# A change to a kernel

A Trainium2 kernel in raw Bass. Each change is traced through the code before it is run; then its result is given, and at the end why.

## The inputs

From the reference program:

~~~python
kernel_name = 'mk_gnn_preln_d1_gnn_r32_c66ab1'
~~~

The reference program's inputs, by name, type and shape:

~~~text
x: float32 [3125, 128]
src: int32 [53125]
dst: int32 [53125]
edge_attr_10: float32 [53125, 10]
edge_attr_4: float32 [53125, 4]
node_vec1: float32 [3125, 1]
L0_gnn_W_sc0: float32 [32, 32]
L0_gnn_W_sc1: float32 [32, 32]
L0_gnn_W_l10: float32 [32, 32]
L0_gnn_W_l11: float32 [32, 32]
L0_gnn_W_l20: float32 [64, 32]
L0_gnn_W_l21: float32 [64, 32]
L0_gnn_W_fc1: float32 [10, 100]
L0_gnn_W_fc2: float32 [100, 128]
~~~

## The kernel

This version passes the check below. Parts that the changes do not touch are left out, as marked.

~~~python
import math
from contextlib import ExitStack
import concourse.bass as bass
from concourse import mybir
P = 128
NODES, FEAT, MUL = 3125, 128, 32
EDGES, BASIS, HID = 53125, 10, 100
BASIS_ROWS = 32
GROUP = 4
CHUNKS = -(-NODES // P)
NP = CHUNKS * P
TQ = 4
QE = TQ * P
QUADS = -(-EDGES // QE)
BODY = 8
SLOTS = 8
EARLY = 4
TURNS = QUADS // BODY
TILES = QUADS * TQ
LEAD = 3
SLOTS_C = CHUNKS + LEAD
FLUSH_AT = (1, 4)
PAIRS = SLOTS_C // 2
FIRST_PAIR = LEAD // 2
WIN = 42
NK = 4
AHEAD = 7
AGG_CUTS = (0, 27, 53, 79, 91, 99)
LN_EPS = 1e-5
STD_AT = 4
HOT_CUTS = (0, 5, 9, 13, 17, 21, 25)
HOTS = len(HOT_CUTS) - 1
LAST_ORDER = (TQ - 1,) + tuple(range(TQ - 1))
HOT_MAX = max(b - a for a, b in zip(HOT_CUTS, HOT_CUTS[1:]))
WARM = 12
WARM_END = 1
ROUND_UP = 0.51
assert GROUP * BASIS_ROWS == P and BODY == 2 * GROUP and BASIS <= BASIS_ROWS
assert QUADS % BODY == 0 and SLOTS == BODY and EARLY < AHEAD < SLOTS
assert SLOTS_C == 2 * PAIRS and PAIRS > TURNS
assert HOT_CUTS[-1] == CHUNKS and HOTS < BODY - 1
C_SELF = math.sin(math.pi / 8) / math.sqrt(MUL)
C_AGG = (math.cos(math.pi / 8) / math.sqrt(2 * MUL) / math.sqrt(16.0)
         / math.sqrt(HID) / math.sqrt(MUL))
C_DOT = C_AGG / math.sqrt(3.0)
C_FC1 = 1.0 / math.sqrt(BASIS)
LOADS = [(0, 4), (4, 8), (12, 13)]
BATCHES = [(0, 4), (4, 4), (8, 4), (12, 4), (16, 9)]
LOAD_OF = [next(i for i, (c, m) in enumerate(LOADS) if c <= b < c + m) for b, _ in BATCHES]
GROUPS = [(c, min(4, CHUNKS - c)) for c in range(0, CHUNKS, 4)]
COLS = CHUNKS + EARLY * TQ
COL_BATCHES = BATCHES + [(CHUNKS + q * TQ, TQ) for q in range(EARLY)]
COL_GROUPS = GROUPS + [(CHUNKS + q * TQ, TQ) for q in range(EARLY)]
assert (len(GROUPS) - 2) % 3 == 2
BATCH_OF = [next(i for i, (b, m) in enumerate(COL_BATCHES) if b <= c < b + m) for c, _ in COL_GROUPS]
W_IN, W_SELF, W_AGG, W_DOT = 0, 128, 256, 384
W_COLS = W_DOT + 3 * 64
C_IDENT, C_NODE_W = 0, 128
C_FIRST = C_NODE_W + W_SELF
C_IOTA = C_NODE_W + W_COLS
C_DUE = C_IOTA + WIN
C_ATTR = C_DUE + QUADS
C_FC2 = C_ATTR + SLOTS_C
C_NODE = C_FC2 + P
C_COLS = C_NODE + CHUNKS
def edge_conv_program(nc, x, consts, fc1_w, src_idx, src_rows, dst_tiles, dst_quads,
                      edge_at, lengths, y_table, out):
    f32, i32 = mybir.dt.float32, mybir.dt.int32
    ALU = mybir.AluOpType
    ACT = mybir.ActivationFunctionType
    AX = mybir.AxisListType
    ctx = ExitStack()
    with ctx:
        def sb(name, shape, dt=f32):
            return ctx.enter_context(nc.sbuf_tensor(name, shape, dt))
        def pb(name):
            return ctx.enter_context(nc.psum_tensor(name, [P, 512], f32))
        def sem(name):
            return ctx.enter_context(nc.semaphore(name))
        out_sb = sb("out_sb", [P, SLOTS_C, FEAT])
        x_sb = out_sb[:, LEAD:, :]
        c_sb = sb("c_sb", [P, C_COLS])
        w_sb = c_sb[:, C_NODE_W:C_NODE_W + W_COLS]
# ... lines 84 to 94 left out
        rstd = sb("rstd", [P, COLS])
        y_scale = sb("y_scale", [P, COLS])
        xn = sb("xn", [P, CHUNKS, FEAT])
        h_t = sb("h_t", [P, CHUNKS, P])
        y_sb = xn
        src_sb = sb("src_sb", [P, P], i32)
        hot = sb("hot", [P, 2, HOT_MAX * P])
        ones = sb("ones", [P, P])
# ... lines 103 to 113 left out
        diag = sb("diag", [QUADS, 2, QUADS])
# ... lines 115 to 130 left out
        agg_ps = [pb(f"agg_ps{i}") for i in range(2)]
        win_ps = pb("win_ps")
        flush_ps = pb("flush_ps")
        last_ps = [flush_ps, edge_ps[2]]
        rows_ps = win_ps[:, 0:FEAT]
        iota_ps = [a[:, NK * WIN:(NK + 1) * WIN] for a in agg_ps]
        xt_ps, y_ps = edge_ps[0:2], edge_ps[2:4] + agg_ps
        self_ps = [flush_ps, win_ps, agg_ps[1]]
        s_x = [sem(f"s_x{i}") for i in range(len(LOADS))]
        s_first = sem("s_first")
        s_const = sem("s_const")
# ... lines 142 to 146 left out
        s_ea = sem("s_ea")
        s_len = [sem(f"s_len{h}") for h in range(2)]
        s_src = sem("s_src")
        s_ones = sem("s_ones")
        s_zero = sem("s_zero")
        s_chain = sem("s_chain")
        s_diag = sem("s_diag")
        s_win = sem("s_win")
# ... lines 155 to 158 left out
        s_warm = sem("s_warm")
        s_xn = sem("s_xn")
        s_xt = sem("s_xt")
        s_ht = sem("s_ht")
        s_y = sem("s_y")
        s_ysb = sem("s_ysb")
        s_scaled = sem("s_scaled")
        s_early = sem("s_early")
        s_table = sem("s_table")
        s_self = sem("s_self")
        s_skip = sem("s_skip")
        s_wscaled = sem("s_wscaled")
        s_iota = sem("s_iota")
        idx_staged = sem("idx_staged")
# ... lines 173 to 177 left out
        fc1_done = sem("fc1_done")
        silu_done = sem("silu_done")
        fc2_done = sem("fc2_done")
        sel_done = sem("sel_done")
        prod_a_done = sem("prod_a_done")
        prod_b_done = sem("prod_b_done")
        agg_done = sem("agg_done")
# ... lines 185 to 192 left out
        s_blank = sem("s_blank")
# ... lines 194 to 204 left out
        y_early = y_src[:, 0:EARLY, :, :].rearrange("p q t f -> p (q t) f")
        def columns(chunks, c, n):
            if c < CHUNKS:
                return chunks[:, c:c + n, :]
            return y_early[:, c - CHUNKS:c - CHUNKS + n, 0:FEAT]
        y_rows = y_table.rearrange("(c p) f -> p c f", p=P)
        out_rows = out.rearrange("(c p) f -> p c f", p=P)
        def last_pairs(pair):
            return nc.s_assert_within(
                pair, FIRST_PAIR, PAIRS - 1,
                skip_runtime_bounds_check_because="the loop over them ends at PAIRS")
        def clear_agg(engine, part):
            cuts = [c * P // 4 for c in AGG_CUTS] + [SLOTS_C * P]
            where = agg[:, :, cuts[part]:cuts[part + 1]]
            if engine is not nc.scalar:
                engine.memset(where, 0.0).then_inc(s_zero, 1)
            else:
                engine.memzero(where).then_inc(s_zero, 1)
        block = ctx.enter_context(nc.Block())
        @block.sync
        def _(sp):
            def load_x(i):
                c, n = LOADS[i]
                sp.dma_start(x_sb[:, c:c + n, :], x_rows[:, c:c + n, :]).then_inc(s_x[i], 16)
            def load_lengths(half, turn):
                cols = bass.ds((turn * 2 + half) * QE, QE)
                sp.dma_start(len_sb[:, half, :], lengths[:, cols]).then_inc(s_len[half], 16)
            sp.sem_inc(s_out, 16)
            sp.dma_start(idx_sb[:, :], src_idx).then_inc(s_idx, 16)
            load_x(0)
            sp.dma_start(c_sb[:, 0:C_FIRST], consts[:, 0:C_FIRST]).then_inc(s_first, 16)
            load_x(1)
            load_x(2)
            sp.dma_start(c_sb[:, C_FIRST:], consts[:, C_FIRST:]).then_inc(s_const, 16)
            sp.dma_start(dq_sb[:, :], dst_quads).then_inc(s_dq, 16)
            sp.dma_start(dst_sb[:, :], dst_tiles).then_inc(s_dst, 16)
            sp.dma_start(fc1_sb[:, :], fc1_w).then_inc(s_fc, 16)
            for half in range(2):
                load_lengths(half, 0)
            sp.dma_start(ea_sb[:, TILES:, :], edge_at[:, TILES:, :]).then_inc(s_ea_first, 16)
            sp.dma_start(src_sb[:, :], src_rows[:, 0:P]).then_inc(s_src, 16)
            for g, (c, n) in enumerate(GROUPS):
                sp.wait_ge(s_ysb, g + 1)
                sp.dma_start(y_rows[:, c:c + n, :], y_sb[:, c:c + n, :]).then_inc(s_table, 16)
            sp.wait_ge(s_table, 16 * len(GROUPS))
            sp.dma_start(ea_sb[:, 0:TILES, :], edge_at[:, 0:TILES, :]).then_inc(s_ea, 16)
            sp.wait_ge(s_again, 1)
            rounds = nc.sync.value_load(rounds_sb[0:1, 0:1], min_val=1, max_val=NP)
            first = nc.sync.value_load(again[0:1, 0:1], min_val=FIRST_PAIR, max_val=TURNS)
            with nc.sync.Fori(0, rounds) as r:
                with nc.sync.Fori(0, TURNS) as b:
                    turn = r * TURNS + b
                    for half in range(2):
                        sp.wait_ge(fc1_done, turn * BODY + GROUP * (half + 1))
                        load_lengths(half, b + 1)
                    sp.wait_ge(hot_apart, turn * HOTS + HOTS)
                    sp.sem_inc(src_begun, 1)
                    sp.dma_start(src_sb[:, :], src_rows[:, bass.ds((b + 1) * P, P)]).then_inc(s_src, 16)
                    sp.wait_ge(flushed, turn * 2 + 4)
                    sp.wait_ge(s_out, turn * 16 + 16)
                    sp.dma_start(out_rows[:, bass.ds(b * 2, 2), :],
                                 out_sb[:, bass.ds(b * 2, 2), :]).then_inc(s_out, 16)
            stores = rounds * TURNS + 1
            sp.wait_ge(s_out, stores * 16)
            sp.sem_inc(landed, 1)
            with nc.sync.Fori(0, PAIRS - first) as k:
                c = last_pairs(first + k) * 2
                for half in range(2):
                    sp.wait_ge(flushed, (rounds * TURNS + k) * 2 + 3 + half)
                    sp.dma_start(out_rows[:, bass.ds(c + half, 1), :],
                                 out_sb[:, bass.ds(c + half, 1), :]).then_inc(s_out, 16)
                sp.wait_ge(s_out, stores * 16 + k * 32 + 32)
                sp.sem_inc(landed, 1)
# ... lines 278 to 288 left out
            def gather(j, step):
                pool.wait_ge(idx_staged, step + 1)
                pool.wait_ge(y_free, step + 1)
                pool.sem_inc(quads_begun, 1)
                slot = (j + EARLY) % SLOTS
                for t in range(TQ if slot < SLOTS - 1 else TQ - 1):
                    pool.indirect_dma_start(
                        y_src[:, slot, t, 0:FEAT], None, y_table[:, :],
                        bass.IndirectOffsetOnAxis(idx_now[:, slot, t:t + 1], 0),
                    ).then_inc(gathered[slot] if slot < SLOTS - 1 else tile_gathered[t], 16)
# ... lines 299 to 307 left out
        def _(act):
            nc.scalar.preload_act_table(ACT.Sqrt)
            clear_agg(nc.scalar, 2)
            def stage(q_col, slot):
                nc.scalar.copy(idx_now[:, slot, :], idx_sb[:, q_col]).then_inc(idx_staged, 1)
# ... lines 313 to 316 left out
            def centre(g):
                c, n = COL_GROUPS[g]
                act.wait_ge(s_mean, BATCH_OF[g] + 1)
                for k in range(c, c + n):
                    nc.scalar.activation(columns(xn, k, 1), columns(x_sb, k, 1), ACT.Identity,
                                         bias=m_neg[:, k:k + 1], scale=2.0).then_inc(s_xn, 1)
            def relu(g):
                c, n = COL_GROUPS[g]
                act.wait_ge(s_xt, g + 1)
                nc.scalar.activation(columns(h_t, c, n),
                                     xt_ps[g % 2][:, 0:n * P].rearrange("p (n f) -> p n f", f=P),
                                     ACT.Relu).then_inc(s_ht, 1)
            def deviations(c, n, count):
                act.wait_ge(s_var, count)
                nc.scalar.activation(std[:, c:c + n], var[:, c:c + n], ACT.Sqrt).then_inc(s_std, 1)
            def one_hot(g, n):
                act.wait_ge(hot_read, n + 1)
                act.sem_inc(hot_begun, 1)
                lo, hi = HOT_CUTS[g], HOT_CUTS[g + 1]
                for c in range(lo, hi):
                    last = nc.scalar.activation(hot[:, g % 2, (c - lo) * P:(c - lo + 1) * P], src_sb[:, :],
                                                ACT.Abs, bias=node_neg[:, c:c + 1], scale=1.0)
                last.then_inc(hot_apart, 1)
                act.wait_ge(hot_apart, n + 1)
                both = hot[:, g % 2, 0:(hi - lo) * P]
                nc.scalar.activation(both, both, ACT.Relu, bias=1.0, scale=-1.0).then_inc(hot_made, 1)
            for g in range(len(GROUPS)):
                centre(g)
# ... lines 345 to 348 left out
                if g >= 1:
                    relu(g - 1)
            relu(len(GROUPS) - 1)
            for g in range(len(GROUPS), len(COL_GROUPS)):
                if g == len(COL_GROUPS) - 1:
                    act.wait_ge(s_src, 16)
                    one_hot(0, 0)
                centre(g)
                if g == len(COL_GROUPS) - 1:
                    deviations(CHUNKS, EARLY * TQ, 2)
                relu(g)
            def early_rows(q):
                c, n = COL_GROUPS[len(GROUPS) + q]
                act.wait_ge(s_y, len(GROUPS) + q + 1)
                for k in range(n):
                    last = nc.scalar.activation(y_early[:, c + k - CHUNKS, 0:FEAT],
                                                y_ps[(len(GROUPS) + q) % 4][:, k * P:(k + 1) * P],
                                                ACT.Copy, scale=y_scale[:, c + k:c + k + 1])
                last.then_inc(s_early, 1)
            def silu(j):
                nc.scalar.activation(h_sb[:, j % 2, :], edge_ps[j % GROUP][:, :], ACT.Silu,
                                     scale=C_FC1).then_inc(silu_done, 1)
            act.wait_ge(s_scaled, 1)
            for q in range(EARLY):
                early_rows(q)
                if q == EARLY - 2:
                    nc.scalar.preload_act_table(ACT.Silu)
                    act.wait_ge(fc1_done, GROUP)
                    silu(0)
                    silu(1)
            def mapped_rows(turn):
                act.wait_ge(hot_read, turn * HOTS + HOTS + 2)
                nc.scalar.copy(y_src[:, SLOTS - 1, TQ - 1, 0:FEAT], rows_ps).then_inc(rows_mapped, 1)
            act.wait_ge(s_rounds, 1)
            rounds = nc.scalar.value_load(rounds_sb[0:1, 0:1], min_val=1, max_val=NP)
            with nc.scalar.Fori(0, rounds) as r:
                with nc.scalar.Fori(0, TURNS) as b:
                    for j in range(BODY):
                        step = r * QUADS + b * BODY + j
                        act.wait_ge(y_free, step + BODY + AHEAD + 1 - EARLY)
                        stage(bass.ds((b * BODY + j + AHEAD) * TQ, TQ), (j + AHEAD) % SLOTS)
                        if j % GROUP < GROUP - 2:
                            act.wait_ge(fc2_done, step + 2)
                            silu(j + 2)
                        turn = r * TURNS + b
# ... lines 394 to 397 left out
                        if j == BODY - 1:
                            act.wait_ge(s_src, turn * 16 + 32)
                            act.sem_inc(hot_begun, 1)
                            one_hot(0, turn * HOTS + HOTS)
                        if j % GROUP == GROUP - 1:
                            act.wait_ge(fc1_done, step + 1 + GROUP)
                            act.wait_ge(fc2_done, step + 2)
                            silu(j + 1)
                            silu(j + 2)
        @block.vector
        def _(dve):
            links = [0]
            def link(ins):
                links[0] += 1
                ins.then_inc(s_chain, 1)
                dve.wait_ge(s_chain, links[0])
            def statistics(i):
                c, n = COL_BATCHES[i]
                if c < CHUNKS:
                    dve.wait_ge(s_x[LOAD_OF[i]], 16)
                else:
                    dve.wait_ge(gathered[(c - CHUNKS) // TQ], 16 * TQ)
                for k in range(c, c + n):
                    last = nc.vector.bn_stats(stats[:, k, :], columns(x_sb, k, 1).rearrange("p o f -> p (o f)"))
                link(last)
                nc.vector.scalar_tensor_tensor(m_neg[:, c:c + n], stats[:, c:c + n, 1], -1.0,
                                               stats[:, c:c + n, 4], ALU.mult,
                                               ALU.subtract).then_inc(s_mean, 1)
            def variances(c, n):
                cs = slice(c, c + n)
                m0, v0, m1, v1 = (stats[:, cs, k] for k in (1, 2, 4, 5))
                nc.vector.tensor_tensor(v_sum[:, cs], v0, v1, ALU.add)
                link(nc.vector.tensor_tensor(m_diff[:, cs], m0, m1, ALU.subtract))
                nc.vector.tensor_scalar(v_sum[:, cs], v_sum[:, cs], 1.0 / FEAT, LN_EPS, ALU.mult, ALU.add)
                link(nc.vector.scalar_tensor_tensor(m_sq[:, cs], m_diff[:, cs], 0.25, m_diff[:, cs],
                                                    ALU.mult, ALU.mult))
                nc.vector.tensor_tensor(var[:, cs], m_sq[:, cs], v_sum[:, cs], ALU.add).then_inc(s_var, 1)
            def scales(c, n, attr_of, count):
                cs = slice(c, c + n)
                dve.wait_ge(s_std, count)
                link(nc.vector.reciprocal(rstd[:, cs], std[:, cs]))
                link(nc.vector.scalar_tensor_tensor(y_scale[:, cs], rstd[:, cs], 0.5, attr_of,
                                                    ALU.mult, ALU.mult))
            def table(g):
                c, n = COL_GROUPS[g]
                dve.wait_ge(s_y, g + 1)
                nc.vector.tensor_tensor(
                    columns(y_sb, c, n), y_ps[g % 4][:, 0:n * P].rearrange("p (c f) -> p c f", f=FEAT),
                    y_scale[:, c:c + n].unsqueeze(2).to_broadcast([P, n, FEAT]), ALU.mult).then_inc(s_ysb, 1)
            nc.vector.memset(ones[:, :], 1.0).then_inc(s_ones, 1)
            clear_agg(nc.vector, 1)
            dve.sem_inc(y_free, BODY + SLOTS - EARLY)
            dve.sem_inc(summed, 1)
            nb, ng = len(BATCHES), len(GROUPS)
            for i in range(nb):
                statistics(i)
                if i == 0:
                    nc.vector.memset(out_sb[:, 0:LEAD, :], 0.0).then_inc(s_blank, 1)
                    clear_agg(nc.vector, 3)
                if i == 2:
                    clear_agg(nc.vector, 4)
            variances(0, CHUNKS)
            dve.wait_ge(s_const, 16)
            nc.vector.tensor_scalar(w_sb[:, W_SELF:W_AGG], w_sb[:, W_SELF:W_AGG], C_SELF, None,
                                    ALU.mult).then_inc(s_wscaled, 1)
            dve.wait_ge(s_dq, 16)
            nc.vector.tensor_reduce(q_min[:, :], dq_sb[:, :], AX.X, ALU.min)
# ... lines 465 to 472 left out
            for a, ends in enumerate((q_min, q_span)):
                last = nc.vector.tensor_scalar(diag[:, a, :], ident[0:QUADS, 0:QUADS], ends[:, 0:1], None,
                                               ALU.mult)
            last.then_inc(s_diag, 1)
            statistics(nb + 1)
            dve.wait_ge(s_win, 1)
            nc.vector.tensor_scalar(base_row[:, 1:], win_ps[0:1, 0:QUADS], float(LEAD * P - WIN), None,
                                    ALU.add)
# ... lines 481 to 483 left out
            nc.vector.tensor_scalar(rounds_sb[:, :], span_top[:, :], 1.0 / WIN, ROUND_UP,
                                    ALU.mult, ALU.add).then_inc(s_rounds, 1)
            nc.vector.tensor_scalar(one_round[:, :], span_top[:, :], float(WIN), float(TURNS - FIRST_PAIR),
                                    ALU.is_lt, ALU.mult)
# ... lines 488 to 490 left out
            nc.vector.tensor_scalar(again[:, :], complete[:, :], float(FIRST_PAIR), None,
                                    ALU.add).then_inc(s_again, 1)
            statistics(nb + 2)
            dve.wait_ge(s_dst, 16)
# ... lines 495 to 503 left out
            for lo, hi, scale in ((0, 32, C_AGG), (32, 64, C_DOT), (64, 128, C_DOT)):
                last = nc.vector.tensor_scalar(w_sb[lo:hi, W_DOT:], w_sb[lo:hi, W_DOT:], scale, None,
                                               ALU.mult)
            last.then_inc(s_wscaled, 1)
            statistics(nb + 3)
            variances(CHUNKS, EARLY * TQ)
            def build_sel(col, i, places):
                for t in range(TQ):
                    last = nc.vector.scalar_tensor_tensor(
                        sel[:, i, t, :, :],
                        places.unsqueeze(1).to_broadcast([P, NK, WIN]),
                        dst_rel[:, bass.ds(col + t, 1)],
                        ea_sb[:, bass.ds(col + t, 1), :].rearrange("p o k -> p (o k)").unsqueeze(2)
                        .to_broadcast([P, NK, WIN]),
                        ALU.is_equal, ALU.mult)
                last.then_inc(sel_done, 1)
            scales(CHUNKS, EARLY * TQ, y_early[:, :, FEAT], 2)
            dve.sem_inc(s_scaled, 1)
            dve.wait_ge(s_ea_first, 16)
            build_sel(TILES, 0, iota)
            dve.wait_ge(s_rounds, 1)
            dve.wait_ge(s_again, 1)
            rounds = nc.vector.value_load(rounds_sb[0:1, 0:1], min_val=1, max_val=NP)
            for g, (c, n) in enumerate(GROUPS):
                dve.wait_ge(s_self, g + 1)
                ps = self_ps[g % 3]
                for k in range(n):
                    last = nc.vector.scalar_tensor_tensor(
                        x_sb[:, c + k, :], ps[:, k * P:(k + 1) * P], y_scale[:, c + k:c + k + 1],
                        x_sb[:, c + k, :], ALU.mult, ALU.add)
                last.then_inc(s_skip, 1)
                if g == len(GROUPS) - 2:
                    dve.wait_ge(s_skip, g + 1)
                    nc.vector.memset(agg_ps[1][:, 0:NK * WIN], 0.0).then_inc(agg_done, 1)
            dve.wait_ge(s_zero, 6)
            dve.wait_ge(s_ea, 16)
            dve.wait_ge(s_early, EARLY)
            dve.wait_ge(s_skip, len(GROUPS))
            for places in iota_ps:
                last = nc.vector.tensor_copy(places, iota)
            last.then_inc(s_iota, 1)
            dve.wait_ge(s_iota, 1)
            def add_sums(base, i, step):
                dve.wait_ge(agg_done, step + 1)
                dve.wait_ge(summed, step + 1)
                here = agg[:, :, bass.ds(base, WIN)]
                nc.vector.tensor_tensor(
                    here, here, agg_ps[i][:, 0:NK * WIN].rearrange("p (k n) -> p k n", k=NK),
                    ALU.add).then_inc(summed, 1)
            def stage(c, half, n, adds):
                dve.wait_ge(mapped, n)
                dve.wait_ge(summed, adds)
                dve.sem_inc(waits_met, 1)
                nc.vector.tensor_copy(stage_sb[:, :, half, :],
                                      agg[:, :, bass.ds(c * P, P)]).then_inc(staged, 1)
            def clear(c, n):
                dve.wait_ge(staged, n)
                dve.sem_inc(waits_met, 1)
                nc.vector.tensor_copy(agg[:, :, bass.ds(c * P, P)],
                                      blank[:, :, :].to_broadcast([P, NK, P])).then_inc(cleared, 1)
                dve.wait_ge(cleared, n)
            def to_output(c, ps, n, turn):
                dve.wait_ge(mapped, n + 2)
                dve.wait_ge(flushed, n + 1)
                dve.wait_ge(s_out, turn * 16 + 16)
                rows = out_sb[:, bass.ds(c, 1), :].rearrange("p o f -> p (o f)")
                nc.vector.scalar_tensor_tensor(
                    rows, ps[:, 0:P], attr_all[:, bass.ds(c, 1)], rows,
                    ALU.mult, ALU.add).then_inc(flushed, 1)
            dve.sem_inc(mapped, 2)
            dve.sem_inc(flushed, 2)
            dve.wait_ge(s_blank, 2)
            with nc.vector.Fori(0, rounds) as r:
                dve.wait_ge(sel_done, r * QUADS + 1)
                nc.vector.tensor_scalar(dst_rel[:, :], dst_rel[:, :], float(WIN), None,
                                        ALU.subtract).then_inc(moved, 1)
                nc.vector.tensor_copy(base_row[:, 0:1], base_row[:, QUADS:]).then_inc(moved, 1)
                dve.wait_ge(moved, r * 3 + 2)
                nc.vector.tensor_scalar(base_row[:, 1:], base_row[:, 1:], float(WIN), float(SLOTS_C * P - WIN),
                                        ALU.add, ALU.min).then_inc(moved, 1)
                dve.wait_ge(moved, r * 3 + 3)
                dve.sem_inc(waits_met, 1)
                with nc.vector.Fori(0, TURNS) as b:
                    turn = r * TURNS + b
                    for j in range(BODY):
# ... lines 589 to 596 left out
                        if j == BODY - 3:
                            next_base = nc.vector.value_load(base_row[0:1, bass.ds(quad + 2, 1)],
                                                             min_val=0, max_val=SLOTS_C * P - WIN)
                        if j == 0:
                            last_base = nc.vector.value_load(base_row[0:1, QUADS:QUADS + 1],
                                                             min_val=0, max_val=SLOTS_C * P - WIN)
                            first = nc.vector.value_load(again[0:1, 0:1], min_val=FIRST_PAIR, max_val=TURNS)
                        if j < BODY - 1:
                            dve.wait_ge(fc2_done, step + 2)
                            dve.wait_ge(gathered[j], turn * (16 * TQ) + 16 * TQ)
# ... lines 607 to 612 left out
                            nc.vector.tensor_tensor(
                                pr[:, :, 0, 1:4, :], w[:, :, 2:3, :].to_broadcast([P, TQ, 3, MUL]),
                                y[:, :, 1:4, :], ALU.mult).then_inc(prod_a_done, 1)
                            nc.vector.tensor_tensor(
                                pr[:, :, 1, 1:4, :], w[:, :, 3:4, :].to_broadcast([P, TQ, 3, MUL]),
                                y[:, :, 1:4, :], ALU.mult).then_inc(prod_b_done, 1)
                            add_sums(base, 1 - i, step)
                            dve.wait_ge(prod_b_done, step + 1)
                            dve.sem_inc(y_free, 1)
                        else:
                            dve.wait_ge(fc2_done, step + 2)
                            for n, t in enumerate(LAST_ORDER):
# ... lines 625 to 636 left out
                                    pr[:, 1, 1:4, :], w[:, 3:4, :].to_broadcast([P, 3, MUL]), y[:, 1:4, :], ALU.mult)
                                if n < TQ - 1:
                                    second_half.then_inc(tile_done, 1)
                                if n == 1:
                                    add_sums(base, 1 - i, step)
                            first_half.then_inc(prod_a_done, 1)
                            second_half.then_inc(prod_b_done, 1)
                            dve.wait_ge(prod_b_done, step + 1)
                            dve.sem_inc(y_free, 1)
                        build_sel((quad + 1) * TQ, (j + 1) % 2, iota_ps[1 - i])
                        for k, at in enumerate(FLUSH_AT):
                            n = turn * 2 + k + 1
                            if j == at:
                                stage(b * 2 + k, k, n, step + 2)
                                clear(b * 2 + k, n)
                            if j == at + 2:
                                to_output(b * 2 + k, flush_ps, n, turn)
            add_sums(last_base, (QUADS - 1) % 2, rounds * QUADS)
            with nc.vector.Fori(0, PAIRS - first) as k:
                n = (rounds * TURNS + k) * 2 + 1
                c = last_pairs(first + k) * 2
# ... lines 658 to 662 left out
        def _(pe):
# ... lines 664 to 667 left out
            for _ in range(WARM):
                last = nc.tensor.matmul(win_ps[:, 0:P], ones[:, :], ones[:, :], start=True, stop=True)
            last.then_inc(s_warm, 1)
            pe.wait_ge(s_first, 16)
            ng = len(COL_GROUPS)
            def transposes(g):
                c, n = COL_GROUPS[g]
                if g >= 2:
                    pe.wait_ge(s_ht, g - 1)
                for k in range(n):
                    pe.wait_ge(s_xn, c + k + 1)
                    last = nc.tensor.transpose(xt_ps[g % 2][:, k * P:(k + 1) * P],
                                               columns(xn, c + k, 1).rearrange("p o f -> p (o f)"), ident)
                last.then_inc(s_xt, 1)
            def maps(g):
                c, n = COL_GROUPS[g]
                pe.wait_ge(s_ht, g + 1)
                if g >= 4:
                    pe.wait_ge(s_ysb, g - 3)
                for k in range(n):
                    last = nc.tensor.matmul(y_ps[g % 4][:, k * P:(k + 1) * P],
                                            columns(h_t, c + k, 1).rearrange("p o f -> p (o f)"),
                                            w_sb[:, W_IN:W_IN + P], start=True, stop=True)
                last.then_inc(s_y, 1)
            for g in range(len(GROUPS)):
                transposes(g)
                if g:
                    maps(g - 1)
            maps(len(GROUPS) - 1)
            pe.wait_ge(s_diag, 1)
            pe.wait_ge(s_warm, 1)
            nc.tensor.matmul(win_ps[:, 0:2 * QUADS], ones[0:QUADS, :],
                             diag[:, :, :].rearrange("q a n -> q (a n)"),
                             start=True, stop=True).then_inc(s_win, 1)
            def self_maps(g):
                c, n = GROUPS[g]
                if g == 1:
                    pe.wait_ge(s_wscaled, 2)
                if g == 2:
                    pe.wait_ge(s_early, 1)
                if g >= 3:
                    pe.wait_ge(s_skip, g - 2)
                for k in range(n):
                    last = nc.tensor.matmul(self_ps[g % 3][:, k * P:(k + 1) * P], h_t[:, c + k, :],
                                            w_sb[:, W_SELF:W_SELF + P], start=True, stop=True)
                last.then_inc(s_self, 1)
            pe.wait_ge(s_wscaled, 1)
            for g in range(len(GROUPS), ng):
                transposes(g)
                if g >= ng - 2:
                    self_maps(g - (ng - 2))
                maps(g)
            def fc1(half):
                for q in range(GROUP):
                    rows = slice(q * BASIS_ROWS, (q + 1) * BASIS_ROWS)
                    nc.tensor.matmul(edge_ps[q][:, :], fc1_sb[rows, :], len_sb[rows, half, :],
                                     start=True, stop=True).then_inc(fc1_done, 1)
            def fc2(j):
                for t in range(TQ):
                    last = nc.tensor.matmul(edge_ps[j % GROUP][:, t * P:(t + 1) * P],
                                            h_sb[:, j % 2, t * P:(t + 1) * P], fc2_sb[:, :], start=True, stop=True)
                last.then_inc(fc2_done, 1)
# ... lines 730 to 733 left out
            pe.wait_ge(s_fc, 16)
            pe.wait_ge(s_len[0], 16)
            pe.wait_ge(s_ht, ng)
            self_maps(2)
            pe.wait_ge(s_early, EARLY - 1)
            fc1(0)
            for g in range(3, len(GROUPS)):
                self_maps(g)
            pe.wait_ge(s_skip, len(GROUPS))
            pe.wait_ge(s_early, EARLY)
            def linear(half, n, ps, read):
                pe.wait_ge(staged, n)
                pe.wait_ge(flushed, read)
                o = ps[:, 0:P]
                nc.tensor.matmul(o, stage_sb[:, 0, half, :], w_sb[:, W_AGG:W_AGG + P], start=True, stop=False)
                for d in range(3):
                    cols = o.rearrange("p (k u) -> p k u", k=4)[:, 0:d + 2:d + 1, :]
                    wd = w_sb[:, W_DOT + 64 * d:W_DOT + 64 * (d + 1)].rearrange("p (k u) -> p k u", k=2)
                    last = nc.tensor.matmul(cols, stage_sb[:, 1 + d, half, :], wd, start=False, stop=(d == 2))
                last.then_inc(mapped, 1)
            def map_rows(g, turn):
                pe.wait_ge(hot_made, turn * HOTS + g + 1)
                if g == 0:
                    pe.wait_ge(rows_mapped, turn + 1)
                lo, hi = HOT_CUTS[g], HOT_CUTS[g + 1]
                for c in range(lo, hi):
                    last = nc.tensor.matmul(rows_ps, hot[:, g % 2, (c - lo) * P:(c - lo + 1) * P], y_sb[:, c, :],
                                            start=(c == 0), stop=(c == CHUNKS - 1))
                last.then_inc(hot_read, 1)
            with nc.tensor.Fori(0, rounds) as r:
                with nc.tensor.Fori(0, TURNS) as b:
                    for j in range(BODY):
# ... lines 766 to 772 left out
                        if j == GROUP - 1:
                            pe.wait_ge(s_len[1], (r * TURNS + b) * 16 + 16)
                            pe.wait_ge(prod_b_done, step + 1)
                            fc1(1)
                        pe.wait_ge(sel_done, step + 1)
                        if j < BODY - 1:
                            pe.wait_ge(prod_a_done, step + 1)
# ... lines 780 to 787 left out
                        else:
                            turn = r * TURNS + b
                            for n, t in enumerate(LAST_ORDER):
# ... lines 791 to 796 left out
                                last = nc.tensor.matmul(agg_ps[i][:, WIN:NK * WIN], prod[:, i, t, 1, :],
                                                        sel[:, i, t, 1:NK, :].rearrange("p k n -> p (k n)"),
                                                        start=False, stop=(n == TQ - 1), skip_group_check=True)
                        last.then_inc(agg_done, 1)
                        if j == BODY - 1:
                            pe.wait_ge(s_len[0], (r * TURNS + b) * 16 + 32)
                            fc1(0)
                        for k, at in enumerate(FLUSH_AT):
                            if j == at + 1:
                                n = (r * TURNS + b) * 2 + k + 1
                                linear(k, n, flush_ps, n + 1)
            for _ in range(WARM_END):
                last = nc.tensor.matmul(edge_ps[3][:, :], ones[:, :], y_sb[:, 0:4, :].rearrange("p c f -> p (c f)"),
                                        start=True, stop=True)
            last.then_inc(s_warm, 1)
            with nc.tensor.Fori(0, PAIRS - first) as k:
                for half in range(2):
                    n = (rounds * TURNS + k) * 2 + half + 1
                    linear(half, n, last_ps[half], n + 1 - half)
def kernel(x, src, dst, edge_attr_10, edge_attr_4, node_vec1, L0_gnn_W_sc0, L0_gnn_W_sc1,
           L0_gnn_W_l10, L0_gnn_W_l11, L0_gnn_W_l20, L0_gnn_W_l21, L0_gnn_W_fc1, L0_gnn_W_fc2):
    import numpy as np
# ... lines 819 to 821 left out
    def by_direction(a):
        v = a[:, MUL:].reshape(-1, MUL, 3).transpose(0, 2, 1).reshape(-1, 3 * MUL)
        return np.concatenate([a[:, :MUL], v], axis=1)
    def padded(a, rows):
        o = np.zeros((rows,) + a.shape[1:], a.dtype)
        o[:a.shape[0]] = a
        return o
    def blocks(w0, w1):
        o = np.zeros((FEAT, FEAT), f)
        for k, w in enumerate((w0, w1, w1, w1)):
            o[k * MUL:(k + 1) * MUL, k * MUL:(k + 1) * MUL] = w
        return o
# ... lines 834 to 836 left out
    E = QUADS * QE
# ... lines 838 to 856 left out
    def tiles(a, extra):
        t = a.reshape((TILES, P) + a.shape[1:])
        t = t.transpose((1, 0) + tuple(range(2, t.ndim)))
        return np.concatenate([t, t[:, :extra]], axis=1)
# ... lines 861 to 872 left out
        "src_rows": np.broadcast_to(last_tiles, (P, last_tiles.size)),
# ... lines 874 to 880 left out
    args = [nc.dram_tensor(k, a.shape, mybir.dt.from_np(a.dtype), kind="ExternalInput").ap()
            for k, a in arrays.items()]
    y_table = nc.dram_tensor("y_table", (NP, FEAT), mybir.dt.float32, kind="Internal").ap()
    out = nc.dram_tensor("out_dram", (SLOTS_C * P, FEAT), mybir.dt.float32, kind="ExternalOutput").ap()
# ... lines 885 to 889 left out
~~~

## The check

Each version is built for the chip and then run in the instruction-level simulator with its race detector on. The run must end, and the outputs must be finite and agree with the reference within bounds. A version can fail by a data race, a semaphore race, a deadlock, NaN or inf, wrong values, a read of memory that it has not written, or a refusal by the build. The simulator fills memory that was never written with NaN and refuses most reads of bytes that still belong to an earlier tile. The race detector takes semaphore waits and drains, with what follows from them, as order. Queue order serves between TensorE's matmuls and transposes, except in the row-tile case below; on another engine it does not order a compute instruction's write after an earlier compute instruction's read, whatever the distance. It also counts as data races, when nothing orders them, two engines on one PSUM bank and 32-partition quadrant, reads included; two matmuls from different row tiles of one tiling mode into one bank and quadrant; and two Pool instructions in which different Q7 cores both read or both write the same 16 partitions, the cores being counted from each operand's start partition. A wait on an engine's compute instruction covers its earlier compute instructions. Most reads of SBUF or PSUM bytes last written under another tensor's name are refused, padding included.

## Change 1, to the kernel above

~~~diff
--- before.py
+++ after.py
@@ -30,10 +30,12 @@
 STD_AT = 4
 HOT_CUTS = (0, 5, 9, 13, 17, 21, 25)
 HOTS = len(HOT_CUTS) - 1
+SEL_PARTS = (range(0, 2), range(2, 3), range(3, TQ))
 LAST_ORDER = (TQ - 1,) + tuple(range(TQ - 1))
 HOT_MAX = max(b - a for a, b in zip(HOT_CUTS, HOT_CUTS[1:]))
 WARM = 12
 WARM_END = 1
+FILL = 4
 ROUND_UP = 0.51
 assert GROUP * BASIS_ROWS == P and BODY == 2 * GROUP and BASIS <= BASIS_ROWS
 assert QUADS % BODY == 0 and SLOTS == BODY and EARLY < AHEAD < SLOTS
@@ -95,7 +97,9 @@
         rstd = sb("rstd", [P, COLS])
         y_scale = sb("y_scale", [P, COLS])
         xn = sb("xn", [P, CHUNKS, FEAT])
-        h_t = sb("h_t", [P, CHUNKS, P])
+        h_all = sb("h_all", [P, SLOTS_C, P])
+        h_t = h_all[:, LEAD:, :]
+        self_scale = sb("self_scale", [P, SLOTS_C])
         y_sb = xn
         src_sb = sb("src_sb", [P, P], i32)
         hot = sb("hot", [P, 2, HOT_MAX * P])
@@ -135,7 +139,6 @@
         rows_ps = win_ps[:, 0:FEAT]
         iota_ps = [a[:, NK * WIN:(NK + 1) * WIN] for a in agg_ps]
         xt_ps, y_ps = edge_ps[0:2], edge_ps[2:4] + agg_ps
-        self_ps = [flush_ps, win_ps, agg_ps[1]]
         s_x = [sem(f"s_x{i}") for i in range(len(LOADS))]
         s_first = sem("s_first")
         s_const = sem("s_const")
@@ -162,11 +165,10 @@
         s_ht = sem("s_ht")
         s_y = sem("s_y")
         s_ysb = sem("s_ysb")
-        s_scaled = sem("s_scaled")
         s_early = sem("s_early")
         s_table = sem("s_table")
-        s_self = sem("s_self")
-        s_skip = sem("s_skip")
+        s_once = sem("s_once")
+        skipped = sem("skipped")
         s_wscaled = sem("s_wscaled")
         s_iota = sem("s_iota")
         idx_staged = sem("idx_staged")
@@ -238,11 +240,11 @@
             sp.dma_start(c_sb[:, C_FIRST:], consts[:, C_FIRST:]).then_inc(s_const, 16)
             sp.dma_start(dq_sb[:, :], dst_quads).then_inc(s_dq, 16)
             sp.dma_start(dst_sb[:, :], dst_tiles).then_inc(s_dst, 16)
+            sp.dma_start(src_sb[:, :], src_rows[:, 0:P]).then_inc(s_src, 16)
             sp.dma_start(fc1_sb[:, :], fc1_w).then_inc(s_fc, 16)
             for half in range(2):
                 load_lengths(half, 0)
             sp.dma_start(ea_sb[:, TILES:, :], edge_at[:, TILES:, :]).then_inc(s_ea_first, 16)
-            sp.dma_start(src_sb[:, :], src_rows[:, 0:P]).then_inc(s_src, 16)
             for g, (c, n) in enumerate(GROUPS):
                 sp.wait_ge(s_ysb, g + 1)
                 sp.dma_start(y_rows[:, c:c + n, :], y_sb[:, c:c + n, :]).then_inc(s_table, 16)
@@ -349,33 +351,23 @@
                 if g >= 1:
                     relu(g - 1)
             relu(len(GROUPS) - 1)
-            for g in range(len(GROUPS), len(COL_GROUPS)):
-                if g == len(COL_GROUPS) - 1:
-                    act.wait_ge(s_src, 16)
-                    one_hot(0, 0)
+            ng = len(GROUPS)
+            centre(ng)
+            act.wait_ge(s_src, 16)
+            one_hot(0, 0)
+            for g in range(ng + 1, len(COL_GROUPS)):
                 centre(g)
                 if g == len(COL_GROUPS) - 1:
                     deviations(CHUNKS, EARLY * TQ, 2)
-                relu(g)
-            def early_rows(q):
-                c, n = COL_GROUPS[len(GROUPS) + q]
-                act.wait_ge(s_y, len(GROUPS) + q + 1)
-                for k in range(n):
-                    last = nc.scalar.activation(y_early[:, c + k - CHUNKS, 0:FEAT],
-                                                y_ps[(len(GROUPS) + q) % 4][:, k * P:(k + 1) * P],
-                                                ACT.Copy, scale=y_scale[:, c + k:c + k + 1])
-                last.then_inc(s_early, 1)
+                relu(g - 1)
+            nc.scalar.preload_act_table(ACT.Silu)
+            relu(len(COL_GROUPS) - 1)
             def silu(j):
                 nc.scalar.activation(h_sb[:, j % 2, :], edge_ps[j % GROUP][:, :], ACT.Silu,
                                      scale=C_FC1).then_inc(silu_done, 1)
-            act.wait_ge(s_scaled, 1)
-            for q in range(EARLY):
-                early_rows(q)
-                if q == EARLY - 2:
-                    nc.scalar.preload_act_table(ACT.Silu)
-                    act.wait_ge(fc1_done, GROUP)
-                    silu(0)
-                    silu(1)
+            act.wait_ge(fc1_done, GROUP)
+            silu(0)
+            silu(1)
             def mapped_rows(turn):
                 act.wait_ge(hot_read, turn * HOTS + HOTS + 2)
                 nc.scalar.copy(y_src[:, SLOTS - 1, TQ - 1, 0:FEAT], rows_ps).then_inc(rows_mapped, 1)
@@ -453,6 +445,8 @@
                 statistics(i)
                 if i == 0:
                     nc.vector.memset(out_sb[:, 0:LEAD, :], 0.0).then_inc(s_blank, 1)
+                    nc.vector.memset(h_all[:, 0:LEAD, :], 0.0).then_inc(s_blank, 1)
+                    nc.vector.memset(self_scale[:, 0:LEAD], 0.0).then_inc(s_blank, 1)
                     clear_agg(nc.vector, 3)
                 if i == 2:
                     clear_agg(nc.vector, 4)
@@ -507,8 +501,8 @@
             last.then_inc(s_wscaled, 1)
             statistics(nb + 3)
             variances(CHUNKS, EARLY * TQ)
-            def build_sel(col, i, places):
-                for t in range(TQ):
+            def build_sel(col, i, places, part=range(TQ)):
+                for t in part:
                     last = nc.vector.scalar_tensor_tensor(
                         sel[:, i, t, :, :],
                         places.unsqueeze(1).to_broadcast([P, NK, WIN]),
@@ -516,32 +510,30 @@
                         ea_sb[:, bass.ds(col + t, 1), :].rearrange("p o k -> p (o k)").unsqueeze(2)
                         .to_broadcast([P, NK, WIN]),
                         ALU.is_equal, ALU.mult)
-                last.then_inc(sel_done, 1)
-            scales(CHUNKS, EARLY * TQ, y_early[:, :, FEAT], 2)
-            dve.sem_inc(s_scaled, 1)
+                if part[-1] == TQ - 1:
+                    last.then_inc(sel_done, 1)
             dve.wait_ge(s_ea_first, 16)
             build_sel(TILES, 0, iota)
+            nc.vector.tensor_copy(self_scale[:, LEAD:], y_scale[:, 0:CHUNKS]).then_inc(s_blank, 1)
+            scales(CHUNKS, EARLY * TQ, y_early[:, :, FEAT], 2)
             dve.wait_ge(s_rounds, 1)
             dve.wait_ge(s_again, 1)
             rounds = nc.vector.value_load(rounds_sb[0:1, 0:1], min_val=1, max_val=NP)
-            for g, (c, n) in enumerate(GROUPS):
-                dve.wait_ge(s_self, g + 1)
-                ps = self_ps[g % 3]
-                for k in range(n):
-                    last = nc.vector.scalar_tensor_tensor(
-                        x_sb[:, c + k, :], ps[:, k * P:(k + 1) * P], y_scale[:, c + k:c + k + 1],
-                        x_sb[:, c + k, :], ALU.mult, ALU.add)
-                last.then_inc(s_skip, 1)
-                if g == len(GROUPS) - 2:
-                    dve.wait_ge(s_skip, g + 1)
-                    nc.vector.memset(agg_ps[1][:, 0:NK * WIN], 0.0).then_inc(agg_done, 1)
-            dve.wait_ge(s_zero, 6)
-            dve.wait_ge(s_ea, 16)
+            def early_rows(g):
+                c, n = COL_GROUPS[g]
+                dve.wait_ge(s_y, g + 1)
+                nc.vector.tensor_tensor(
+                    columns(y_sb, c, n), y_ps[g % 4][:, 0:n * P].rearrange("p (c f) -> p c f", f=FEAT),
+                    y_scale[:, c:c + n].unsqueeze(2).to_broadcast([P, n, FEAT]), ALU.mult).then_inc(s_early, 1)
+            for g in range(ng, len(COL_GROUPS)):
+                early_rows(g)
             dve.wait_ge(s_early, EARLY)
-            dve.wait_ge(s_skip, len(GROUPS))
+            nc.vector.memset(agg_ps[1][:, 0:NK * WIN], 0.0).then_inc(agg_done, 1)
             for places in iota_ps:
                 last = nc.vector.tensor_copy(places, iota)
             last.then_inc(s_iota, 1)
+            dve.wait_ge(s_zero, 6)
+            dve.wait_ge(s_ea, 16)
             dve.wait_ge(s_iota, 1)
             def add_sums(base, i, step):
                 dve.wait_ge(agg_done, step + 1)
@@ -568,11 +560,15 @@
                 dve.wait_ge(s_out, turn * 16 + 16)
                 rows = out_sb[:, bass.ds(c, 1), :].rearrange("p o f -> p (o f)")
                 nc.vector.scalar_tensor_tensor(
+                    rows, ps[:, P:2 * P], self_scale[:, bass.ds(c, 1)], rows,
+                    ALU.mult, ALU.add).then_inc(skipped, 1)
+                dve.wait_ge(skipped, n)
+                nc.vector.scalar_tensor_tensor(
                     rows, ps[:, 0:P], attr_all[:, bass.ds(c, 1)], rows,
                     ALU.mult, ALU.add).then_inc(flushed, 1)
             dve.sem_inc(mapped, 2)
             dve.sem_inc(flushed, 2)
-            dve.wait_ge(s_blank, 2)
+            dve.wait_ge(s_blank, 5)
             with nc.vector.Fori(0, rounds) as r:
                 dve.wait_ge(sel_done, r * QUADS + 1)
                 nc.vector.tensor_scalar(dst_rel[:, :], dst_rel[:, :], float(WIN), None,
@@ -597,9 +593,10 @@
                         if j == BODY - 3:
                             next_base = nc.vector.value_load(base_row[0:1, bass.ds(quad + 2, 1)],
                                                              min_val=0, max_val=SLOTS_C * P - WIN)
-                        if j == 0:
+                        if j == 2:
                             last_base = nc.vector.value_load(base_row[0:1, QUADS:QUADS + 1],
                                                              min_val=0, max_val=SLOTS_C * P - WIN)
+                        if j == 3:
                             first = nc.vector.value_load(again[0:1, 0:1], min_val=FIRST_PAIR, max_val=TURNS)
                         if j < BODY - 1:
                             dve.wait_ge(fc2_done, step + 2)
@@ -637,13 +634,16 @@
                                     pr[:, 1, 1:4, :], w[:, 3:4, :].to_broadcast([P, 3, MUL]), y[:, 1:4, :], ALU.mult)
                                 if n < TQ - 1:
                                     second_half.then_inc(tile_done, 1)
-                                if n == 1:
+                                if n == 0:
                                     add_sums(base, 1 - i, step)
+                                if n < TQ - 1:
+                                    build_sel((quad + 1) * TQ, 0, iota_ps[1 - i], SEL_PARTS[n])
                             first_half.then_inc(prod_a_done, 1)
                             second_half.then_inc(prod_b_done, 1)
                             dve.wait_ge(prod_b_done, step + 1)
                             dve.sem_inc(y_free, 1)
-                        build_sel((quad + 1) * TQ, (j + 1) % 2, iota_ps[1 - i])
+                        if j < BODY - 1:
+                            build_sel((quad + 1) * TQ, (j + 1) % 2, iota_ps[1 - i])
                         for k, at in enumerate(FLUSH_AT):
                             n = turn * 2 + k + 1
                             if j == at:
@@ -651,6 +651,8 @@
                                 clear(b * 2 + k, n)
                             if j == at + 2:
                                 to_output(b * 2 + k, flush_ps, n, turn)
+                nc.vector.memset(self_scale[:, 0:2 * TURNS], 0.0).then_inc(s_once, 1)
+                dve.wait_ge(s_once, r + 1)
             add_sums(last_base, (QUADS - 1) % 2, rounds * QUADS)
             with nc.vector.Fori(0, PAIRS - first) as k:
                 n = (rounds * TURNS + k) * 2 + 1
@@ -694,29 +696,25 @@
                 if g:
                     maps(g - 1)
             maps(len(GROUPS) - 1)
-            pe.wait_ge(s_diag, 1)
-            pe.wait_ge(s_warm, 1)
-            nc.tensor.matmul(win_ps[:, 0:2 * QUADS], ones[0:QUADS, :],
-                             diag[:, :, :].rearrange("q a n -> q (a n)"),
-                             start=True, stop=True).then_inc(s_win, 1)
-            def self_maps(g):
-                c, n = GROUPS[g]
-                if g == 1:
-                    pe.wait_ge(s_wscaled, 2)
-                if g == 2:
-                    pe.wait_ge(s_early, 1)
-                if g >= 3:
-                    pe.wait_ge(s_skip, g - 2)
-                for k in range(n):
-                    last = nc.tensor.matmul(self_ps[g % 3][:, k * P:(k + 1) * P], h_t[:, c + k, :],
-                                            w_sb[:, W_SELF:W_SELF + P], start=True, stop=True)
-                last.then_inc(s_self, 1)
-            pe.wait_ge(s_wscaled, 1)
-            for g in range(len(GROUPS), ng):
+            def windows():
+                pe.wait_ge(s_diag, 1)
+                pe.wait_ge(s_warm, 1)
+                nc.tensor.matmul(win_ps[:, 0:2 * QUADS], ones[0:QUADS, :],
+                                 diag[:, :, :].rearrange("q a n -> q (a n)"),
+                                 start=True, stop=True).then_inc(s_win, 1)
+            def fill():
+                for _ in range(FILL):
+                    nc.tensor.matmul(flush_ps[:, 0:P], ones[:, :], ones[:, :], start=True, stop=True)
+            fill()
+            transposes(len(GROUPS))
+            windows()
+            for g in range(len(GROUPS) + 1, ng):
+                fill()
                 transposes(g)
-                if g >= ng - 2:
-                    self_maps(g - (ng - 2))
-                maps(g)
+                fill()
+                maps(g - 1)
+            fill()
+            maps(ng - 1)
             def fc1(half):
                 for q in range(GROUP):
                     rows = slice(q * BASIS_ROWS, (q + 1) * BASIS_ROWS)
@@ -734,16 +732,16 @@
             pe.wait_ge(s_fc, 16)
             pe.wait_ge(s_len[0], 16)
             pe.wait_ge(s_ht, ng)
-            self_maps(2)
             pe.wait_ge(s_early, EARLY - 1)
             fc1(0)
-            for g in range(3, len(GROUPS)):
-                self_maps(g)
-            pe.wait_ge(s_skip, len(GROUPS))
+            pe.wait_ge(s_wscaled, 2)
+            pe.wait_ge(s_blank, 4)
             pe.wait_ge(s_early, EARLY)
-            def linear(half, n, ps, read):
+            def linear(half, n, ps, read, c):
                 pe.wait_ge(staged, n)
                 pe.wait_ge(flushed, read)
+                nc.tensor.matmul(ps[:, P:2 * P], h_all[:, bass.ds(c, 1), :].rearrange("p o f -> p (o f)"),
+                                 w_sb[:, W_SELF:W_SELF + P], start=True, stop=True)
                 o = ps[:, 0:P]
                 nc.tensor.matmul(o, stage_sb[:, 0, half, :], w_sb[:, W_AGG:W_AGG + P], start=True, stop=False)
                 for d in range(3):
@@ -804,15 +802,16 @@
                         for k, at in enumerate(FLUSH_AT):
                             if j == at + 1:
                                 n = (r * TURNS + b) * 2 + k + 1
-                                linear(k, n, flush_ps, n + 1)
+                                linear(k, n, flush_ps, n + 1, b * 2 + k)
             for _ in range(WARM_END):
                 last = nc.tensor.matmul(edge_ps[3][:, :], ones[:, :], y_sb[:, 0:4, :].rearrange("p c f -> p (c f)"),
                                         start=True, stop=True)
             last.then_inc(s_warm, 1)
             with nc.tensor.Fori(0, PAIRS - first) as k:
+                c = last_pairs(first + k) * 2
                 for half in range(2):
                     n = (rounds * TURNS + k) * 2 + half + 1
-                    linear(half, n, last_ps[half], n + 1 - half)
+                    linear(half, n, last_ps[half], n + 1 - half, c + half)
 def kernel(x, src, dst, edge_attr_10, edge_attr_4, node_vec1, L0_gnn_W_sc0, L0_gnn_W_sc1,
            L0_gnn_W_l10, L0_gnn_W_l11, L0_gnn_W_l20, L0_gnn_W_l21, L0_gnn_W_fc1, L0_gnn_W_fc2):
     import numpy as np
~~~

### Trace

1. Hunks in order.
- Constants: `SEL_PARTS` is (0,1), (2), (3); `FILL` is 4.
- `h_t` becomes a view of `h_all` [P,28,128] from slot 3; new `self_scale` [P,28].
- `self_ps`, `s_scaled`, `s_self`, `s_skip` go; `s_once`, `skipped` come.
- SP: the `src_sb` load moves earlier.
- ACT: `one_hot(0, 0)` moves to after `centre(7)`; relu lags centre by one; `early_rows` leaves; `silu(0)`, `silu(1)` follow.
- DVE setup: two memsets on `s_blank`, `self_scale` copy, `build_sel` parts, `early_rows`, the `agg_ps[1]` memset.
- DVE loop: `to_output` gains a skip term; `value_load`s move; `build_sel` is split at j = 7; `self_scale` is cleared after each round.
- PE: `self_maps` goes; `windows`, `fill` and a lagged `maps` come; `linear` gains a matmul into columns 128 to 255.

2. Numbers. CHUNKS = 25, GROUPS = 7, COL_GROUPS = 11, QUADS = 104, TURNS = 13, SLOTS_C = 28, PAIRS = 14. `h_all` and `self_scale` add about 1.6 KiB per partition. The full space total cannot be formed from the printed lines.

3. Can the new PE/ACT/DVE order lock? PE runs transposes(7), `windows`, transposes(8), maps(7), transposes(9), maps(8), transposes(10), maps(9), maps(10). transposes(7) needs `s_xn` from `centre(7)`, hence the mean of `statistics(nb)`. That call is in a left-out line; the printed `statistics(nb + 1)` follows `s_diag`, so its place in the sequence is before. Then `windows` meets `s_diag`, and DVE passes `s_win` to reach `statistics(nb + 2)`. transposes(8) needs `s_ht` 7, which relu(6) gives, and `centre(8)`, whose statistics precede the `s_win` wait. ACT's relu(7) needs `s_xt` 8, from transposes(7). transposes(9) needs `s_ht` 8; transposes(10) needs 9, from relu(8), issued before the `deviations` call. That call waits `s_var` 2, which DVE reaches without waiting for PE beyond `s_win`. `scales` then meets `s_std` 2. The chain drains.

4. Does the earlier `one_hot(0, 0)` read `node_neg` before its load? If it is a slice of `c_sb`, `s_const` must be behind ACT. `centre(7)` waits `s_mean` 6, and DVE executed `dve.wait_ge(s_const, 16)` before that statistics call, so the order follows. The `hot_read` start value is on a left-out line. It cannot be PE's 730 to 733: the old order would have blocked there too, since PE got there only after relu(10), which followed `one_hot`.

5. `early_rows` on DVE. Group 7 reads `agg_ps[1]`, 8 `edge_ps[2]`, 9 `edge_ps[3]`, 10 `agg_ps[0]`. Each waits `s_y` g+1, so PE has finished reading the in-place `y_early` columns and writing the bank. maps(10) waits `s_ysb` 7; maps(7) waits 4, so old contents are consumed. `fc1(0)` overwrites `edge_ps[0:4]` after `s_ht` 11 and `s_early` 3, which cover both xt banks and groups 7 to 9. The `agg_ps[1]` memset and the iota copies come after `s_early` 4, ordering the same-engine reads before those writes. `y_scale` is linked inside `scales`.

6. Does the first `add_sums` read a cleared bank? `agg_done` 1 comes from the memset. PE's first increment needs `prod_a_done` 1, issued after `dve.wait_ge(s_iota, 1)`, which covers the memset. The two sources cannot swap.

7. `s_blank`: DVE gives out, h_all, self_scale and the copy, 4 in all; the old wait of 2 implies one further increment on a left-out line, total 5, matching the DVE wait. PE waits only 4. Could an increment from another engine stand in for the copy? PE has already passed `s_early` 3, and `early_rows` follows all four DVE increments. All four are therefore ordered before the wait, whichever engine owns the fifth. `h_all[:, 0:3]` is safe for PE. The rest of `h_all` is covered by `s_ht` 11, and `W_SELF` by `s_wscaled` 2.

8. `win_ps` and `flush_ps`. `map_rows` first writes `win_ps` after PE's `s_wscaled` 2, which DVE issues after its `win_ps` reads. `fill` writes `flush_ps`, which no other engine touches then, and `linear` follows on TensorE. `ones` was already awaited for the warm matmuls in the passing text; the waiting line itself is left out.

9. `linear`: the self matmul closes its group, then `o` starts with `start=True`. The PSUM page of the Trainium skill says this clears written bits of the whole bank but not data, and the self columns are never accumulated again. The columns of `o` are all written before the three accumulating matmuls. PE waits `flushed` n+1 before writing `flush_ps`. DVE waits `mapped` n+2, incremented by the last matmul, before reading either half; its first read is awaited through `skipped`, the second through `flushed`. No overlap in the bank.

10. `skipped`: turn 0 gives n = 1, 2; the last turn of round 0 gives 25, 26. The tail starts at rounds·26 + 1 and fits if each half calls `to_output` once, as the `flushed` counts require (lines 658 to 662 are left out). The wait also orders the second update of `rows` after the first. In the tail, half 1 uses `edge_ps[2]`, whose last silu is long past: the final silus take `edge_ps[0]` and `edge_ps[1]`.

11. Is the self term added once? Round 0 covers slots 0 to 25 with the true scale. The memset then zeroes columns 0 to 25, after the j = 6 `skipped` wait has ordered the last reader, and `s_once` orders the next. Slots 26 and 27 appear only in the tail, where their scale remains. A tail from pair 1 reads zeros for 2 to 25. Slots 0 to 2 hold zero scale and zero `h_all`. `out_sb` now keeps raw x until then; no later printed reader expects the sum.

12. Split `build_sel` at j = 7. At n = 0, `add_sums` waits `agg_done` step+1, so step 6's matmuls, the last readers of `sel[:, 0]` and writers of `agg_ps[0]`, are done. `build_sel` then reads `iota_ps[0]` while PE works on `agg_ps[1]`. Parts cover tiles 0,1 / 2 / 3, and only the last increments `sel_done`. PE's next write of `agg_ps[0]` also needs step 8's `prod_a_done`. Step 6 on PE does not depend on later tiles of step 7, so the earlier wait does not block. `first_half` and `second_half` still name the n = 3 instructions.

13. Operands: the skip instruction has one PSUM tensor input, an SBUF one and an SBUF pointer scalar. The stationary operand takes a register offset in a later dimension, not the partition one. The moved `value_load`s still precede their uses.

14. No printed line gives a fault. The riskiest new access is the tail and loop read of `ps[:, P:2 * P]` beside the accumulating half of the same bank, closed by `dve.wait_ge(mapped, n + 2)` and PE's `pe.wait_ge(flushed, read)`. The remaining doubt lies in the left-out lines, chiefly the fifth `s_blank` increment. The forecast is a pass.

Verdict before the run: it passes the check (chance of passing: 79 in 100).

### Result

The version was refused by the build.

~~~text
AssertionError: a register-held lhsT / LDWEIGHTS address is not supported with float32 operands
  line 884, in kernel: edge_conv_program(nc, *args, y_table, out)
  line 664, in edge_conv_program: @block.tensor
  line 805, in _: linear(k, n, flush_ps, n + 1, b * 2 + k)
  line 743, in linear: nc.tensor.matmul(ps[:, P:2 * P], h_all[:, bass.ds(c, 1), :].rearrange("p o f -> p (o f)"),
~~~

## Trying a fix

The build refuses a float32 `lhsT` whose address is held in a register. In `linear` the change takes its stationary operand from `h_all[:, bass.ds(c, 1), :]`; at the quoted call `c` is `b * 2 + k`, with `b` a loop register. The tail call has the same slip through `last_pairs(first + k) * 2`. Step 13 checked only the dimension of the offset. A repair needs a stationary operand at a static address. DVE already copies `agg` from a register offset into `stage_sb` before each `linear`, so `stage` can also copy the `h_all` block into a two-half buffer: `mapped` covers reuse and `staged` covers arrival. TensorE then reads `h_all` no more there, so its `s_blank` wait of 4 among likely five increments, one perhaps unordered, has no purpose and goes.

~~~diff
--- before.py
+++ after.py
@@ -101,4 +101,5 @@
         h_t = h_all[:, LEAD:, :]
         self_scale = sb("self_scale", [P, SLOTS_C])
+        h_now = sb("h_now", [P, 2, P])
         y_sb = xn
         src_sb = sb("src_sb", [P, P], i32)
@@ -547,4 +548,6 @@
                 dve.wait_ge(summed, adds)
                 dve.sem_inc(waits_met, 1)
+                nc.vector.tensor_copy(h_now[:, half, :],
+                                      h_all[:, bass.ds(c, 1), :].rearrange("p o f -> p (o f)"))
                 nc.vector.tensor_copy(stage_sb[:, :, half, :],
                                       agg[:, :, bass.ds(c * P, P)]).then_inc(staged, 1)
@@ -736,10 +739,9 @@
             fc1(0)
             pe.wait_ge(s_wscaled, 2)
-            pe.wait_ge(s_blank, 4)
             pe.wait_ge(s_early, EARLY)
-            def linear(half, n, ps, read, c):
+            def linear(half, n, ps, read):
                 pe.wait_ge(staged, n)
                 pe.wait_ge(flushed, read)
-                nc.tensor.matmul(ps[:, P:2 * P], h_all[:, bass.ds(c, 1), :].rearrange("p o f -> p (o f)"),
+                nc.tensor.matmul(ps[:, P:2 * P], h_now[:, half, :],
                                  w_sb[:, W_SELF:W_SELF + P], start=True, stop=True)
                 o = ps[:, 0:P]
@@ -803,5 +805,5 @@
                             if j == at + 1:
                                 n = (r * TURNS + b) * 2 + k + 1
-                                linear(k, n, flush_ps, n + 1, b * 2 + k)
+                                linear(k, n, flush_ps, n + 1)
             for _ in range(WARM_END):
                 last = nc.tensor.matmul(edge_ps[3][:, :], ones[:, :], y_sb[:, 0:4, :].rearrange("p c f -> p (c f)"),
@@ -809,8 +811,7 @@
             last.then_inc(s_warm, 1)
             with nc.tensor.Fori(0, PAIRS - first) as k:
-                c = last_pairs(first + k) * 2
                 for half in range(2):
                     n = (rounds * TURNS + k) * 2 + half + 1
-                    linear(half, n, last_ps[half], n + 1 - half, c + half)
+                    linear(half, n, last_ps[half], n + 1 - half)
 def kernel(x, src, dst, edge_attr_10, edge_attr_4, node_vec1, L0_gnn_W_sc0, L0_gnn_W_sc1,
            L0_gnn_W_l10, L0_gnn_W_l11, L0_gnn_W_l20, L0_gnn_W_l21, L0_gnn_W_fc1, L0_gnn_W_fc2):
~~~

Both calls of `linear` now load weights from a static address. The DVE copy precedes the instruction that raises `staged`, and `early_rows` has already ordered DVE after all the relus through `s_y`. The wait for `s_blank` 5 covers the blank slots. `h_now` adds 1 KiB per partition to an unknown total. The tail lines that likely call `stage` are left out, and the refusal stopped the build before any simulation, so a hidden race remains the main risk. Chance of passing: 80 in 100.

The patched version passed the check.

The run confirms that a static `h_now[:, half, :]` cures the fault and that the program keeps its order under the race detector; the patched version was not run on a chip. It gives up only the direct read of `h_all`, for one more Vector copy per `stage`. The patched version also dropped the `s_blank` wait. "One perhaps unordered" guessed at a left-out line. By step 7 the four Vector increments were ordered before that wait through `s_early`, so the data was safe.

## Why change 1 failed

The rule comes from the message: this build takes no float32 stationary operand whose address is held in a register. The old `self_maps` used `h_t[:, c + k, :]` with Python integers, so its addresses were fixed when the kernel was built. The old `linear` took `stage_sb[:, 0, half, :]`, likewise fixed, after the Vector engine had copied the runtime slot of `agg` there.

On a chip. The build refuses this version, so no program exists and nothing reaches a chip.

The trace in hindsight. Step 13 went wrong: "The stationary operand takes a register offset in a later dimension, not the partition one." The sentence itself is true, but the step asked only about the partition rule and passed the operand; whether the weight load accepts a register-held address in float32 was assumed.

The printed code gave a warning. Every other printed matmul has an lhsT with fixed indices, such as `stage_sb[:, 0, half, :]` and `hot[:, g % 2, ...]`. The register-indexed `agg[:, :, bass.ds(c * P, P)]` is first copied by the Vector engine into `stage_sb`. That pattern does not prove the rule, but it makes a direct register lhsT a new form to be checked.

Step 14 said "No printed line gives a fault", which is false, since the refused matmul is printed in the diff. It therefore ranked the wrong access as riskiest, the bank shared by the two column ranges that `linear` writes. Its other doubt, the fifth `s_blank` increment, was not the reported fault either. Step 8 closed the use of `ones` on the passing text, and step 4 closed `hot_read` on the old order having run, rather than on a wait; the run of the patched version reported no fault in either.

To carry over. When a change moves a float32 matmul into a runtime loop, check whether the address of its lhsT depends on a register, the loop's or a loaded one. This builder refuses that, so the matmul needs an lhsT at a fixed address; copying the slice to a fixed buffer first is one way.
